# A change to a kernel

A Trainium2 kernel in raw Bass. Each change is traced through the code before it is run; then its result is given, and at the end why.

## The inputs

The reference program's inputs, by name, type and shape:

~~~text
L0_attn_x: float32 [4, 1024, 256]
L0_attn_w_attn: float32 [256, 768]
L0_attn_w_proj: float32 [256, 256]
L0_ffn_wqkv: float32 [2, 256, 1536]
L0_ffn_q_scale: float32 [2, 64]
L0_ffn_k_scale: float32 [2, 64]
L0_ffn_wo: float32 [2, 512, 256]
L0_ffn_ln_g: float32 [2, 256]
L0_ffn_ln_b: float32 [2, 256]
L0_ffn_w1: float32 [2, 256, 1364]
L0_ffn_b1: float32 [2, 1364]
L0_ffn_w2: float32 [2, 682, 256]
L0_ffn_b2: float32 [2, 256]
L1_attn_Wq: float32 [256, 256]
L1_attn_bq: float32 [256]
L1_attn_Wk: float32 [256, 256]
L1_attn_bk: float32 [256]
L1_attn_Wv: float32 [256, 256]
L1_attn_bv: float32 [256]
L1_attn_Wu: float32 [256, 256]
L1_attn_bu: float32 [256]
L1_attn_Wo: float32 [256, 256]
L1_attn_bo: float32 [256]
L1_attn_ln_w: float32 [256]
L1_attn_ln_b: float32 [256]
L1_ffn_W1: float32 [1024, 256]
L1_ffn_b1: float32 [1024]
L1_ffn_W2: float32 [256, 1024]
L1_ffn_b2: float32 [256]
~~~

## The kernel

This version passes the check below. Parts that the changes do not touch are left out, as marked.

~~~python
from contextlib import ExitStack
import numpy as np
import concourse.bass as bass
from concourse import mybir
F32 = mybir.dt.float32
F32R = mybir.dt.float32r
BF16 = mybir.dt.bfloat16
ALU = mybir.AluOpType
ACT = mybir.ActivationFunctionType
AX = mybir.AxisListType
P = 128
B, N, D = 4, 1024, 256
TB = N // P
NT = B * TB
KD = D // P
DEPTH = 2
NRUN = 2 * DEPTH
HEADS, DH = 8, 64
# ... lines 19 to 21 left out
CH = -(-HID // P)
HTAIL = HID - (CH - 1) * P
TAILG = 64
U = 4
# ... lines 26 to 28 left out
BIG = 3.0e38
W1_MAIN = (CH - 1) * P
W1_PIECES = ((W1_MAIN, HID, W1_MAIN), (0, 0, W1_MAIN), (2 * W1_MAIN, W1_MAIN, HTAIL), (2 * W1_MAIN + TAILG, HID + W1_MAIN, HTAIL))
KW = 192
# ... lines 33 to 35 left out
CF = FF // P
HALF = CF // 2
RING = 4
LAST0 = (CH - 1) * GRP * NRUN
# ... lines 40 to 50 stand in the diff
    inv = (f(1.0) / np.power(f(10000.0), half / f(DH))).astype(f)
    t = np.arange(N, dtype=f)
    fr = t[:, None] * inv[None, :]
    fr = np.concatenate([fr, fr], -1)
    base = (half + f(0.4 * DH)) / f(1.4 * DH)
# ... lines 56 to 58 left out
    sign = np.concatenate([-np.ones(DH // 2, f), np.ones(DH // 2, f)])
    cos, sin = np.cos(fr).astype(f), np.sin(fr).astype(f)
    tabs = [-SCALE * cos * sc, -SCALE * sin * sc * sign, cos / sc, sin / sc * sign]
    rot = np.stack([a.astype(f).reshape(TB, P, DH).transpose(1, 0, 2) for a in tabs], 1)
# ... lines 63 to 81 left out
def build(nc, a, out):
    ctx = ExitStack()
    with ctx:
        scope = [ctx]
        def sb(name, shape, dt=F32):
            return scope[-1].enter_context(nc.sbuf_tensor(name, shape, dt))
        def sem(name):
            return ctx.enter_context(nc.semaphore(name))
# ... lines 90 to 93 left out
        bank = [ctx.enter_context(nc.psum_tensor(f"bank{i}", [P, 512], F32))[:, :] for i in range(2)]
        scores = ctx.enter_context(nc.psum_tensor("scores", [P, 3 * 512], F32))
        bank += [scores[:, 512 * i:512 * (i + 1)] for i in range(3)]
        bank.append(ctx.enter_context(nc.psum_tensor("bank5", [P, 512], F32))[:, :])
        pair_bank = ctx.enter_context(nc.psum_tensor("pair_bank", [P, 2 * 512], F32))
# ... lines 99 to 133 left out
        s_raw, s_raw2, s_small = sem("raw"), sem("raw2"), sem("small")
        s_prepA, s_prepB, s_prepV, s_prepP = sem("prepA"), sem("prepB"), sem("prepV"), sem("prepP")
# ... lines 136 to 144 left out
        ss, rn = sb("ss", [P, 16]), [sb(f"rn{i}", [P, 16]) for i in range(U)]
# ... lines 146 to 148 left out
        nm = [sb(f"nmax{i}", [P, HEADS]) for i in range(2)]
        sums = [sb(f"sums{i}", [P, HEADS]) for i in range(2)]
        Pb = [sb(f"prob{i}", [P, 2 * KW]) for i in range(NG)]
# ... lines 152 to 254 left out
        s_ld = [sem(f"s_ld{i}") for i in range(U)]
        s_st = [sem(f"s_st{i}") for i in range(U)]
        s_stb = sem("s_stb")
        s_vs = [sem(f"s_vs{i}") for i in range(U)]
        s_x = [sem(f"s_x{i}") for i in range(2)]
# ... lines 260 to 266 stand in the diff
        s_dvAG, s_plRV, s_dvXN, s_peTR, s_acHI, s_dvLO = sem("s_dvAG"), sem("s_plRV"), sem("s_dvXN"), sem("s_peTR"), sem("s_acHI"), sem("s_dvLO")
        s_dvGH, s_peG, s_peA, s_acU, s_dvHD, s_xxHH = sem("s_dvGH"), sem("s_peG"), sem("s_peA"), sem("s_acU"), sem("s_dvHD"), sem("s_xxHH")
        s_dvHL, s_peW2, s_dvYB, s_peHF, s_sHB, s_mdvY = sem("s_dvHL"), sem("s_peW2"), sem("s_dvYB"), sem("s_peHF"), sem("s_sHB"), sem("s_mdvY")
        s_lndvST, s_lndvAG, s_lnplRV, s_lndvXN, s_lnsST = sem("s_lndvST"), sem("s_lndvAG"), sem("s_lnplRV"), sem("s_lndvXN"), sem("s_lnsST")
        z_dvST, z_dvAG, z_plRV, z_acXN, z_peTR, z_acHT = sem("z_dvST"), sem("z_dvAG"), sem("z_plRV"), sem("z_acXN"), sem("z_peTR"), sem("z_acHT")
        z_dvHT, z_peQK, z_peV, z_acRL, z_acEX, z_dvQK = sem("z_dvHT"), sem("z_peQK"), sem("z_peV"), sem("z_acRL"), sem("z_acEX"), sem("z_dvQK")
        z_acV, z_peTQ, z_acTQ, z_peAT, z_dvAT, z_peNU = sem("z_acV"), sem("z_peTQ"), sem("z_acTQ"), sem("z_peAT"), sem("z_dvAT"), sem("z_peNU")
        z_peDL, z_acSC, z_acCY, z_dvDN, z_dvRC, z_dvY = sem("z_peDL"), sem("z_acSC"), sem("z_acCY"), sem("z_dvDN"), sem("z_dvRC"), sem("z_dvY")
        z_peTY, z_acTY, z_dvTY, z_pePR, z_dvX, z_plLB = sem("z_peTY"), sem("z_acTY"), sem("z_dvTY"), sem("z_pePR"), sem("z_dvX"), sem("z_plLB")
        z_dvYS, z_dvYA, z_plYR, z_acYN = sem("z_dvYS"), sem("z_dvYA"), sem("z_plYR"), sem("z_acYN")
        z_peTK, z_acTK, z_peYB = sem("z_peTK"), sem("z_acTK"), sem("z_peYB")
        s_acHH = sem("s_acHH")
        g_peKV, g_dvKV, g_acK, g_peKK, g_dvC, g_peQ = sem("g_peKV"), sem("g_dvKV"), sem("g_acK"), sem("g_peKK"), sem("g_dvC"), sem("g_peQ")
        g_acQ, g_peO, g_dvS2, g_dvA2, g_acO, g_plR2 = sem("g_acQ"), sem("g_peO"), sem("g_dvS2"), sem("g_dvA2"), sem("g_acO"), sem("g_plR2")
        g_peU, g_acXN, g_plO, g_dvU = sem("g_peU"), sem("g_acXN"), sem("g_plO"), sem("g_dvU")
        g_plBO = sem("g_plBO")
# ... lines 283 to 289 stand in the diff
                      z_dvHT, z_peQK, z_peV, z_acRL, z_acEX, z_dvQK, z_acV, z_peTQ, z_acTQ, z_peAT, z_dvAT, z_peNU,
                      z_peDL, z_acSC, z_acCY, z_dvDN, z_dvRC, z_dvY, z_peTY, z_acTY, z_dvTY, z_pePR, z_dvX, z_plLB,
                      z_dvYS, z_dvYA, z_plYR, z_acYN, z_peTK, z_acTK, z_peYB, g_peKV, g_dvKV,
                      g_acK, g_peKK, g_dvC, g_peQ, g_acQ, g_peO, g_dvS2, g_dvA2, g_acO, g_plR2, g_peU, g_acXN, g_plO,
                      g_dvU, g_plBO]
# ... lines 295 to 301 stand in the diff
            return bank[5]
        EARLY_AT = (NT + 7, NT + 9, NT + 11)
        EARLY = len(EARLY_AT)
        SLOTS = range(-2, NT + TB + 6)
        def tensor_program(e):
# ... lines 307 to 309 left out
            def inside(T):
                return not isinstance(T, int) or 0 <= T < NT
# ... lines 312 to 320 left out
            for x in everything[0::2]:
                e.sem_inc(x, OFF)
# ... lines 323 to 336 left out
            def pass_A(run, ffn_first):
# ... lines 338 to 346 left out
                def qT_read(T):
                    e.wait_ge(s_acKT[0], R0 + T + 1 + OFF)
                def kT_read(T):
                    e.wait_ge(s_acKT[1], R0 + T + 1 + OFF)
                def hT_read(T):
                    e.wait_ge(s_dvHT, R0 + T + 1 + OFF)
                def y_read(T):
                    e.wait_ge(s_dvY, R0 + T + 1 + OFF)
                def ht(T, u):
# ... lines 356 to 362 stand in the diff
                def proj(o, u, c0, n):
                    for k in range(KD):
                        w = (slice(None), k, slice(c0, c0 + n))
                        lt = slice(k * P, (k + 1) * P)
# ... lines 367 to 370 left out
                def qk_(T, u, j):
                    G = R0 + T
                    early = isinstance(T, int) and T < 3
                    e.wait_ge(s_dvHT, G + 1 + OFF)
                    if j == 0 and not early:
                        qT_read(T - 2)
                    elif j == 0 and T == (1 if run == DEPTH else 2):
# ... lines 378 to 384 stand in the diff
                    G = R0 + T
                    e.wait_ge(s_dvHT, G + 1 + OFF)
                    if isinstance(T, int) and T == 0:
                        e.wait_ge(s_prepB, need['B'] + (2 if run else 4) + OFF)
                        if run == DEPTH:
                            q_read(0)
                    elif isinstance(T, int) and T == 1:
                        kT_read(0)
                    elif isinstance(T, int) and T == 2:
# ... lines 394 to 397 left out
                def tr_(T, u, j):
                    G = R0 + T
                    e.wait_ge(s_plAD[0] if j == 0 else s_dvQN, G + 1 + OFF)
# ... lines 401 to 416 left out
                def sc_(T, u):
                    G = R0 + T
                    r = u % 2
                    e.wait_ge(s_acKT[0], G + 1 + OFF)
                    e.wait_ge(s_acKT[1], G + 1 + OFF)
                    for g in range(NG):
                        e.wait_ge(s_acPT[g], G + OFF)
                    e.sem_inc(s_passed, 1)
                    for n, (odd, even, piece) in enumerate(SCORE_ORDER):
                        if n == 5:
                            e.wait_ge(s_peSB, G + 1 + OFF)
                            e.sem_inc(s_passed, 1)
                        for half_ in range(2):
                            for h in (odd, even):
                                i = h // 4
                                m0, l0 = SCORE_AT[h] + DH * i, SCORE_AT[h] + P * (1 - i)
                                pp = slice(DH * (h % 2), DH * (h % 2) + DH)
                                c = h // 2
                                rows = slice(DH * half_, DH * half_ + DH)
                                queries = qT[r][pp, c * P + DH * half_:c * P + DH * half_ + DH]
                                if piece == 0:
                                    keys = kT[pp, c, (u - 1 + half_) % U, :]
                                    o = scores[rows, m0:m0 + P]
                                else:
                                    keys = kT[pp, c, (u - half_) % U, rows]
                                    o = scores[rows, l0:l0 + DH]
                                opens = piece == 0 and h in (1, 4, 5)
# ... lines 444 to 458 stand in the diff
                    i.then_inc(s_pePT[gi], 1)
                def pv_(T, u):
                    G = R0 + T
                    for g in range(NG):
                        e.wait_ge(s_acPT[g], G + 1 + OFF)
                    e.wait_ge(s_acV, G + 1 + OFF)
# ... lines 465 to 470 stand in the diff
                    keys = (V[before_], V[u], Vleft[u % 2][0], Vleft[1 - u % 2][1])
                    def product(gi, i, x, rows, start):
                        h = PAIRS[gi][i]
                        cols = slice(DH * (h % 2), DH * (h % 2) + DH)
# ... lines 475 to 491 stand in the diff
                    if inside(T - 1):
                        y_read(T - 1)
                    for c in range(KI):
                        lt = slice(c * P, (c + 1) * P)
                        i = three(projected, OTh[:, lt], OTl[:, lt], wo_h[:, c, :], wo_l[:, c, :], c == 0, c == KI - 1)
                    i.then_inc(s_peWO, 1)
                def slot(T, u):
                    if inside(T):
                        sc_(T, u)
                    if inside(T - 1):
# ... lines 502 to 523 stand in the diff
                    for u in range(U):
                        slot(U * it + u, u)
                def begin():
                    ht(0, 0)
                    e.wait_ge(s_prepV, need['V'] + 1 + OFF)
                    qk_(0, 0, 1)
                    ht(1, 1)
# ... lines 531 to 534 left out
                    ht(2, 2)
# ... lines 536 to 613 left out
            def ffn(pas, cb, l0, final=False, next_loads=None, more=False, follow=None):
# ... lines 615 to 636 left out
                def piece(n, c, par):
# ... lines 638 to 753 left out
            def linear_attention():
                ready = {}
                def ht(T, u):
                    r = u % 2
                    e.wait_ge(z_acXN, T + 1 + OFF)
                    e.wait_ge(z_acV, T + OFF)
                    for k in range(KD):
                        i = e.transpose(bank[1][:, k * P:(k + 1) * P], Xn0[r][:, k * P:(k + 1) * P], identf)
                    i.then_inc(z_peTR, 1)
# ... lines 763 to 789 left out
                def sc_(T, u):
                    r = u % 2
                    e.wait_ge(z_acTQ, T + 1 + OFF)
                    e.wait_ge(z_acTK, T + 1 + OFF)
                    e.wait_ge(z_dvAT, 4 * T + OFF)
                    if T == 0:
                        e.wait_ge(s_prepB, ready['B'] + OFF)
                        e.wait_ge(s_dvYB, U * GRP * DEPTH + OFF)
                    for c in range(4):
                        for g in range(4):
                            rg = slice(32 * g, 32 * g + 32)
                            i = e.matmul(bank[4 + g][:, c * P:(c + 1) * P], lin_kT(T)[rg, c, :], lin_qT(T)[rg, c, :], start=True, stop=True)
                    i.then_inc(z_peAT, 1)
# ... lines 803 to 1021 left out
            first, early, rest = ffn(NRUN + 1, CH * GRP * NRUN + CF * GRP, False, True)
# ... lines 1023 to 1030 left out
        def scalar_program(e):
# ... lines 1032 to 1034 left out
            def inside(T):
                return not isinstance(T, int) or 0 <= T < NT
# ... lines 1037 to 1043 left out
            for x in everything[1:61:2]:
                e.sem_inc(x, OFF)
            e.dma_start(rot[:, :, :, :].rearrange('p a t d -> p (a t d)'), a['c_rot']).then_inc(s_small, 16)
            for i, name in enumerate(('L0_ffn_q_scale', 'L0_ffn_k_scale')):
                e.dma_start(scales[:, i * DH:(i + 1) * DH], a[name][bass.ds(0, 1), :].to_broadcast([P, DH])).then_inc(s_small, 16)
            for x in everything[61::2]:
                e.sem_inc(x, OFF)
# ... lines 1051 to 1081 left out
            def pass_A(run):
                R0 = NT * run
                def ht(T, u):
                    e.wait_ge(s_peHT, R0 + T + 1 + OFF)
                    e.activation(hTh[u % 2][:, :], input_bank(run, T)[:, 0:D], ACT.Copy).then_inc(s_acHT, 1)
# ... lines 1087 to 1091 left out
                def v_(T, u):
                    G = R0 + T
                    e.wait_ge(s_peV, G + 1 + OFF)
                    e.wait_ge(s_pePV[0], G - 2 + OFF)
                    e.wait_ge(s_pePV[1], G - 2 + OFF)
                    e.activation(V[u][:, :], v_bank(run, T), ACT.Copy).then_inc(s_acV, 1)
                def tr_(T, u, j):
                    r = u % 2
                    o = qT[r][:, :] if j == 0 else kT[:, :, u, :]
# ... lines 1101 to 1137 stand in the diff
                        v_(T + 2, (u + 2) % U)
# ... lines 1139 to 1153 stand in the diff
                def begin():
                    ht(0, 0)
                    if run:
# ... lines 1157 to 1161 left out
                    ht(1, 1)
# ... lines 1163 to 1228 left out
            def w1_piece(i):
                W1 = raw[:, 0:KD * 2 * HID].rearrange('p (k n) -> p k n', k=KD)
                d0, s0, n = W1_PIECES[i]
                if i == 2:
                    e.wait_ge(s_prepV, need['V'] + OFF)
                e.activation(w1_h[:, :, d0:d0 + n], W1[:, :, s0:s0 + n], ACT.Copy).then_inc(s_prepA, 1)
# ... lines 1235 to 1254 left out
            def ffn(pas, cb, l0, final=False, next_loads=None, more=False, follow=None):
# ... lines 1256 to 1258 left out
                def tr(n, par):
# ... lines 1260 to 1262 left out
                    for k in range(KD):
                        e.wait_ge(s_peTR, 2 * G + k + 1 + OFF)
                        if l0 and not behind:
                            e.activation(gF[k][:, :], bank[k][:, :], ACT.Identity, bias=vec[:, 4 + k:5 + k], scale=vec[:, k:k + 1]).then_inc(s_acHI, 1)
# ... lines 1267 to 1278 left out
                def piece(n, c):
# ... lines 1280 to 1287 left out
                    if l0:
                        e.wait_ge(s_dvHD, ci - 1 + OFF)
                        e.activation(gate[p2][0:m, :], bg[gp, :], ACT.Gelu, bias=bias1[gp, CH + c:CH + c + 1]).then_inc(s_acU, 1)
                    else:
                        e.wait_ge(s_dvHL, ci - 1 + OFF)
                        e.activation(hid[p2][:, :], bg[:, :], ACT.Relu, bias=bias2[:, c:c + 1]).then_inc(s_acU, 1)
# ... lines 1294 to 1297 left out
                def size(W, i):
                    e.activation(rot[:, :, :, :].rearrange('p a t d -> p (a t d)'), W, ACT.Abs, accum_out=thr[:, i:i + 1]).then_inc(s_prepA, 1)
# ... lines 1300 to 1357 left out
            def linear_attention():
                def tile(buf, T):
                    return flat(buf[:, bass.ds(T, 1), :])
                def xn(T, u):
# ... lines 1362 to 1364 left out
                    e.activation(Xn0[r][:, :], tile(X, T), ACT.Identity, bias=nm0[:, r:r + 1], scale=rv0[:, r:r + 1]).then_inc(z_acXN, 1)
# ... lines 1366 to 1369 left out
                def ht(T, u):
                    r = u % 2
                    e.wait_ge(z_peTR, T + 1 + OFF)
                    e.activation(lin_h(T)[0][:, :], bank[1][:, 0:D], ACT.Copy).then_inc(z_acHT, 1)
# ... lines 1374 to 1459 left out
            def gated_attention():
# ... lines 1461 to 1468 left out
                def xn(T):
# ... lines 1470 to 1472 left out
                    e.activation(Xn1[T % 2][:, :], X[:, T, :], ACT.Identity, bias=nm1[:, x:x + 1], scale=rv1[:, x:x + 1]).then_inc(g_acXN, 1)
# ... lines 1474 to 1481 left out
                def q(g, c):
# ... lines 1483 to 1485 left out
                    e.activation(q1[:, c, x0:x0 + U * P], bank[4][:, :], ACT.Relu, bias=vec[:, c:c + 1]).then_inc(g_acQ, 1)
                def o_(T):
# ... lines 1488 to 1490 left out
                    e.activation(o1[x][:, :], bank[6 + T % 2][:, 0:D], ACT.Identity, bias=nm2[:, x:x + 1], scale=rv2[:, x:x + 1]).then_inc(g_acO, 1)
# ... lines 1492 to 1525 left out
            first, early, rest = ffn(NRUN + 1, CH * GRP * NRUN + CF * GRP, False, True)
# ... lines 1527 to 1533 left out
        def vector_program(e):
# ... lines 1535 to 1537 left out
            def inside(T):
                return not isinstance(T, int) or 0 <= T < NT
# ... lines 1540 to 1556 left out
            def ln_stats(n):
# ... lines 1558 to 1564 left out
                e.sem_inc(s_passed, 1)
# ... lines 1566 to 1568 left out
            def ln_norm(n):
                r = n if isinstance(n, int) and n < 2 else 0
                e.wait_ge(s_lnplRV, 2 * n + 4 + OFF)
                e.sem_inc(s_passed, 1)
# ... lines 1573 to 1575 left out
            def first_stats(part):
# ... lines 1577 to 1581 left out
                e.sem_inc(s_passed, 1)
# ... lines 1583 to 1585 left out
            def first_norm_rows(part):
                e.wait_ge(s_lnplRV, 2 * part + 2 + OFF)
                e.sem_inc(s_passed, 1)
# ... lines 1589 to 1611 left out
            def ffn_stats(pas, l0, n, u0=0, u1=U):
# ... lines 1613 to 1615 left out
                elif pas == NRUN and u0 == 0:
                    e.wait_ge(s_mdvY, 2 * GRP + 2 * n + 2 + OFF)
                    e.sem_inc(s_passed, 1)
# ... lines 1619 to 1624 left out
                e.sem_inc(s_passed, 1)
# ... lines 1626 to 1628 left out
            def pass_A(run, finish, ffn_norm, ffn_first):
                R0 = NT * run
                def ht(T, u):
                    e.wait_ge(s_acHT, R0 + T + 1 + OFF)
                    e.tensor_tensor(hTl[u % 2][:, :], input_bank(run, T)[:, 0:D], hTh[u % 2][:, :].bitcast(F32), ALU.subtract).then_inc(s_dvHT, 1)
# ... lines 1634 to 1637 left out
                def qk_(T, u, j):
# ... lines 1639 to 1645 left out
                    hf = DH // 2
# ... lines 1647 to 1649 left out
                    e.tensor_tensor(o2_[:, :, 0:hf], x_[:, :, hf:DH], tab(2 * j + 1, 0, hf), ALU.mult)
                    e.tensor_tensor(o2_[:, :, hf:DH], x_[:, :, 0:hf], tab(2 * j + 1, hf, DH), ALU.mult).then_inc(s_dvRT[j], 1)
# ... lines 1652 to 1656 left out
                def sum_(T, u, j):
# ... lines 1658 to 1660 left out
                    e.tensor_reduce(ss[:, j * HEADS:(j + 1) * HEADS], heads(half(u, j)), AX.X, ALU.add).then_inc(s_dvSS[j], 1)
                def norm_(T, u, j):
                    G = R0 + T
# ... lines 1664 to 1693 stand in the diff
                    e.wait_ge(s_acOT, G + 1 + OFF)
                    e.tensor_tensor(OTl[:, :].rearrange('p (a c) -> p a c', a=2), numerator, OTh[:, :].bitcast(F32).rearrange('p (a c) -> p a c', a=2), ALU.subtract).then_inc(s_dvOT, 1)
                def wo_(T, u):
                    G = R0 + T
                    e.wait_ge(s_peWO, G + 1 + OFF)
                    e.tensor_tensor(tile(Y, T), projected, tile(Y, T), ALU.add).then_inc(s_dvY, 1)
                def extra(it, u):
                    last = isinstance(it, int) and it == NIT - 1
                    if last and u == U - 2:
                        ffn_stats(run, True, 0)
                    if run == 0 and u == 1 and not (isinstance(it, int) and it > GRP - 3):
                        ln_norm(it + 2)
                    if run == 0 and u == U - 2 and not (isinstance(it, int) and it > GRP - 4):
                        ln_stats(it + 3)
                def slot(T, u):
# ... lines 1709 to 1718 stand in the diff
                    if inside(T):
                        rs_(T, u, 1)
                    if inside(T + 1):
                        norm_(T + 1, (u + 1) % U, 1)
                    if inside(T + 3):
                        ht(T + 3, (u + 3) % U)
                    if inside(T + 2):
                        sum_(T + 2, (u + 2) % U, 1)
                    if inside(T - 1):
                        ot_(T - 1, (u - 1) % U)
# ... lines 1729 to 1831 left out
            def w1_piece(i):
                W1 = raw[:, 0:KD * 2 * HID].rearrange('p (k n) -> p k n', k=KD)
                d0, s0, n = W1_PIECES[i]
# ... lines 1835 to 1837 left out
                e.tensor_tensor(w1_l[:, :, d0:d0 + n], W1[:, :, s0:s0 + n], w1_h[:, :, d0:d0 + n].bitcast(F32), ALU.subtract).then_inc(s_prepV, 1)
# ... lines 1839 to 1858 left out
            def ffn(pas, cb, l0, final=False, next_loads=None, more=False, follow=None):
# ... lines 1860 to 1889 left out
                def gated_piece(n, c):
# ... lines 1891 to 1901 left out
                    e.scalar_tensor_tensor(hid[p2][0:m, :], (bg if tail else ba)[0:m, :], bias1[0:m, c:c + 1], gate[p2][0:m, :], ALU.add, ALU.mult).then_inc(s_dvHD, 1)
# ... lines 1903 to 1923 left out
                def w2_(n, par, u0, u1):
                    G = G0 + n
                    acc = (bank[6], bank[7]) if l0 or par == 0 else (bank[3], bank[5])
                    for u in range(u0, u1):
# ... lines 1928 to 1930 left out
                        if l0:
                            e.tensor_tensor(v, o, v, ALU.add).then_inc(s_dvYB, 1)
# ... lines 1933 to 2024 left out
            def linear_attention():
# ... lines 2026 to 2038 left out
                def ht(T, u):
                    r = u % 2
                    e.wait_ge(z_acHT, T + 1 + OFF)
                    e.tensor_tensor(lin_h(T)[1][:, :], bank[1][:, 0:D], lin_h(T)[0][:, :].bitcast(F32), ALU.subtract).then_inc(z_dvHT, 1)
# ... lines 2043 to 2149 left out
            def gated_attention():
# ... lines 2151 to 2172 left out
                def kv(T):
                    e.wait_ge(g_peKV, T + 1 + OFF)
                    e.wait_ge(g_peKK, T - 1 + OFF)
                    e.tensor_tensor(kvb[T % 2][:, :], bank[1 + T % 2][:, :], bkv, ALU.add).then_inc(g_dvKV, 1)
                def u_(T):
                    e.wait_ge(g_peU, T + 1 + OFF)
                    e.wait_ge(g_plO, 2 * T - 2 + OFF)
                    e.tensor_tensor(u1[T % 2][:, :], bank[5][:, 0:D], burow, ALU.add).then_inc(g_dvU, 1)
                def clamp(b):
# ... lines 2182 to 2192 left out
                    e.tensor_tensor(pos[:, :], pos[:, :], neg[:, :], ALU.add).then_inc(g_dvC, 1)
# ... lines 2194 to 2202 left out
                def y_(T):
# ... lines 2204 to 2208 left out
                    e.tensor_tensor(y1[T % 2][:, :], y1[T % 2][:, :], ulb[:, T % UR, :], ALU.add).then_inc(z_dvY, 1)
# ... lines 2210 to 2212 left out
                def pr(T):
                    e.wait_ge(z_pePR, NT + T + 1 + OFF)
                    e.wait_ge(g_plBO, T + 1 + OFF)
                    e.tensor_tensor(X[:, T, :], bank[5][:, 0:D], X[:, T, :], ALU.add).then_inc(z_dvX, 1)
# ... lines 2217 to 2270 left out
            stats_, norm, first, early, rest = ffn(NRUN + 1, CH * GRP * NRUN + CF * GRP, False, True)
# ... lines 2272 to 2286 left out
        def gpsimd_program(e):
# ... lines 2288 to 2290 left out
            def inside(T):
                return not isinstance(T, int) or 0 <= T < NT
# ... lines 2293 to 2307 left out
            def first_rstd(part):
                u = slice(0, 1) if part == 0 else slice(1, U)
                e.wait_ge(s_lndvAG, part + 1 + OFF)
                e.tensor_tensor(rstd[0][:, u], meanvar[0][:, u, 1], eps[:, u], ALU.add).then_inc(s_lnplRV, 1)
                e.wait_ge(s_lnplRV, 2 * part + 1 + OFF)
                e.tensor_tensor(rstd[0][:, u], rstd[0][:, u], mhalf[:, u], ALU.pow).then_inc(s_lnplRV, 1)
            def ln_rstd(n):
                r = n if isinstance(n, int) and n < 2 else 0
                e.wait_ge(s_lndvAG, n + 2 + OFF)
                e.tensor_tensor(rstd[r][:, :], meanvar[r][:, :, 1], eps[:, 0:U], ALU.add).then_inc(s_lnplRV, 1)
# ... lines 2318 to 2326 left out
            def rotary(i):
                j, part, hf = i // 3, i % 3, DH // 2
                sc_ = scales[:, j * DH:(j + 1) * DH]
                c_, s_ = (rot[:, 2 * j, :, :], rot[:, 2 * j + 1, :, :])
                if part == 0:
                    e.tensor_tensor(c_, c_, sc_.unsqueeze(1).to_broadcast([P, TB, DH]), ALU.mult).then_inc(s_prepB, 1)
                elif part == 1:
                    e.tensor_tensor(s_[:, :, 0:hf], s_[:, :, 0:hf], sc_[:, hf:DH].unsqueeze(1).to_broadcast([P, TB, hf]), ALU.mult).then_inc(s_prepB, 1)
                else:
                    e.tensor_tensor(s_[:, :, hf:DH], s_[:, :, hf:DH], sc_[:, 0:hf].unsqueeze(1).to_broadcast([P, TB, hf]), ALU.mult).then_inc(s_prepB, 1)
# ... lines 2337 to 2372 left out
            def ffn_stats(pas, l0, n):
                G = GRP * pas + n
                e.wait_ge(s_dvAG, G + 1 + OFF)
                e.tensor_tensor(rv[:, :], mv[:, :, 1], eps[:, 0:U], ALU.add).then_inc(s_plRV, 1)
                e.wait_ge(s_plRV, 2 * G + 1 + OFF)
                e.tensor_tensor(rv[:, :], rv[:, :], mhalf[:, 0:U], ALU.pow).then_inc(s_plRV, 1)
            def pass_A(run):
                R0 = NT * run
                def half(u, j):
                    return qk[u % 2][:, j * INNER:(j + 1) * INNER]
                def pow_(T, u):
# ... lines 2384 to 2391 stand in the diff
                    e.tensor_tensor(rn[u][:, :], ss[:, :], mhalf[:, :], ALU.pow).then_inc(s_plRN, 1)
                def add_(T, u, j):
                    G = R0 + T
                    e.wait_ge(s_dvSS[j], G + 1 + OFF)
                    e.wait_ge(s_dvRT[j], G + 1 + OFF)
                    w = slice(j * INNER, (j + 1) * INNER)
                    e.tensor_tensor(half(u, j), t1[:, w], t2[:, w], ALU.add).then_inc(s_plAD[j], 1)
                def pn_(T, u, gi):
                    G = R0 + T
                    e.wait_ge(s_dvRS[gi // 2], G + 1 + OFF)
# ... lines 2402 to 2409 stand in the diff
                    e.tensor_copy(mask0, masksel[:, bass.ds(odd, 1), :].rearrange('p a k -> p (a k)')).then_inc(s_plM0, 1)
                def extra(it, u):
                    last = isinstance(it, int) and it == NIT - 1
                    if u == 1 and (not last):
                        mask_of(it + 1)
                    if run == 0 and u == U - 1 and not (isinstance(it, int) and it > GRP - 4):
                        ln_rstd(it + 3)
                if run:
                    mask_of(0)
                def slot(T, u):
                    if inside(T + 1):
                        add_(T + 1, (u + 1) % U, 1)
# ... lines 2422 to 2431 stand in the diff
                    for u in range(U):
                        slot(U * it + u, u)
                        extra(it, u)
# ... lines 2435 to 2503 left out
            def ffn(pas, cb, l0, final=False, next_loads=None, more=False, follow=None):
# ... lines 2505 to 2518 left out
                def merge(n):
# ... lines 2520 to 2522 left out
                    e.wait_ge(s_mdvY, 2 * GRP * (pas // DEPTH) + 2 * n + 1 + OFF)
                    e.tensor_tensor(flat(v), flat(v), flat(w), ALU.add).then_inc(s_mdvY, 1)
# ... lines 2525 to 2559 left out
            def linear_attention():
# ... lines 2561 to 2572 left out
                def deviation(rv, nm, mv, done, earlier):
                    e.tensor_tensor(rv, mv[:, :, 1], eps[:, 0:1], ALU.add).then_inc(done, 1)
                    e.tensor_scalar(nm, mv[:, :, 0], -1.0, None, ALU.mult).then_inc(done, 1)
# ... lines 2576 to 2578 left out
                    e.tensor_tensor(nm, nm, rv, ALU.mult).then_inc(done, 1)
# ... lines 2580 to 2604 left out
                def slots(merge):
                    e.wait_ge(s_peG, CH * GRP * DEPTH + OFF)
# ... lines 2607 to 2630 left out
            def gated_attention():
# ... lines 2632 to 2639 left out
                def deviation(rv, nm, mv, n, done, before):
                    e.tensor_tensor(rv, mv[:, :, 1], eps[:, 0:n], ALU.add).then_inc(done, 1)
                    e.tensor_scalar(nm, mv[:, :, 0], -1.0, None, ALU.mult).then_inc(done, 1)
# ... lines 2643 to 2707 left out
            def inside(T):
                return not isinstance(T, int) or 0 <= T < NT
# ... lines 2710 to 3032 left out
~~~

## The check

Each version is built for the chip and then run in the instruction-level simulator with its race detector on. The run must end, and the outputs must be finite and agree with the reference within bounds. A version can fail by a data race, a semaphore race, a deadlock, NaN or inf, wrong values, a read of memory that it has not written, or a refusal by the build. The simulator fills memory that was never written with NaN and refuses most reads of bytes that still belong to an earlier tile.

## Change 1, to the kernel above

~~~diff
--- before.py
+++ after.py
@@ -40,11 +40,12 @@
 OFF = 16
 ZEROS = 48
 LATE = 2 * TB
-PAIRS = [(0, 4), (1, 5), (2, 6), (3, 7)]
+PAIRS = [(0, 4), (2, 6), (1, 5), (3, 7)]
 NG = len(PAIRS)
+EXP_ORDER = (((0, 1), (1, 1), (0, 0), (1, 0)), ((2, 0), (3, 0), (2, 1), (3, 1)))
 SCORE_AT = (384, 768, 576, 1344, 0, 960, 192, 1152)
 SCORE_ORDER = ((1, 4, 0), (1, 4, 1), (5, 6, 1), (5, 6, 0), (7, 0, 0), (7, 0, 1), (3, 2, 0), (3, 2, 1))
-TURN_BANK = (3, 2, 2, 4)
+TURN_BANK = (2, 3, 4, 2)
 def shape_constants():
     f = np.float32
     half = np.arange(0, DH, 2, dtype=f)
@@ -260,7 +261,7 @@
         s_passed = ctx.enter_context(nc.semaphore("s_passed"))
         s_peHT, s_acHT, s_dvHT, s_peV, s_acV, s_plRN = sem("s_peHT"), sem("s_acHT"), sem("s_dvHT"), sem("s_peV"), sem("s_acV"), sem("s_plRN")
         s_peQK, s_acSQ, s_dvRT, s_dvSS, s_plAD, s_peKT, s_acKT = ([sem(f"{x}{j}") for j in "qk"] for x in ("s_peQK", "s_acSQ", "s_dvRT", "s_dvSS", "s_plAD", "s_peKT", "s_acKT"))
-        s_dvQN, s_peS, s_peSB = sem("s_dvQN"), sem("s_peS"), sem("s_peSB")
+        s_dvQN, s_peS, s_peSA, s_peSB = sem("s_dvQN"), sem("s_peS"), sem("s_peSA"), sem("s_peSB")
         s_dvMX, s_acEX, s_plPN, s_pePT, s_acPT = ([sem(f"{x}{g}") for g in range(NG)] for x in ("s_dvMX", "s_acEX", "s_plPN", "s_pePT", "s_acPT"))
         s_pePV, s_dvRS = ([sem(f"{x}{h}") for h in range(2)] for x in ("s_pePV", "s_dvRS"))
         s_acOT, s_dvOT, s_peWO, s_dvY, s_plM0, s_dvST = sem("s_acOT"), sem("s_dvOT"), sem("s_peWO"), sem("s_dvY"), sem("s_plM0"), sem("s_dvST")
@@ -283,7 +284,7 @@
         everything = [s_prepV, *s_x, s_raw, s_lndvST, s_lndvAG, s_lnplRV, s_lndvXN, s_lnsST, s_prepA, s_prepB, s_small, s_raw2,
                       *s_ld, s_prepP, s_stb, *s_vs, *s_st,
                       s_peHT, s_acHT, s_dvHT, s_peV, s_acV, s_plRN, *s_peQK, *s_acSQ, *s_dvRT, *s_dvSS, *s_plAD, s_dvQN, *s_peKT,
-                      *s_acKT, s_peS, s_peSB, *s_dvMX, *s_acEX, *s_plPN, *s_pePT, *s_acPT, *s_pePV, *s_dvRS,
+                      *s_acKT, s_peS, s_peSA, s_peSB, *s_dvMX, *s_acEX, *s_plPN, *s_pePT, *s_acPT, *s_pePV, *s_dvRS,
                       s_acOT, s_dvOT, s_peWO, s_dvY, s_plM0, s_dvST, s_dvAG, s_plRV, s_dvXN, s_peTR, s_acHI, s_dvLO,
                       s_dvGH, s_peG, s_peA, s_acU, s_dvHD, s_xxHH, s_acHH, s_dvHL, s_peW2, s_dvYB, s_peHF, s_sHB, s_mdvY,
                       z_dvST, z_dvAG, z_plRV, z_acXN, z_peTR, z_acHT,
@@ -295,7 +296,9 @@
         def spare(run, T):
             return run != DEPTH and isinstance(T, int) and 1 <= T < 3
         def input_bank(run, T):
-            return bank[2 + T] if spare(run, T) else bank[1]
+            if spare(run, T):
+                return bank[2 + T]
+            return bank[1] if isinstance(T, int) and T < 3 else bank[6][:, 2 * P:4 * P]
         def v_bank(run, T):
             return bank[0] if run == DEPTH and isinstance(T, int) and T == 0 else bank[5]
         def k_turn_bank():
@@ -356,7 +359,7 @@
                     G = R0 + T
                     e.wait_ge(s_ld[u], 32 * ((G - u) // U + 1) + OFF)
                     into = input_bank(run, T)
-                    if not spare(run, T) and not (isinstance(T, int) and T == 0):
+                    if run == DEPTH and isinstance(T, int) and 1 <= T < 3:
                         k_read(T - 1)
                     e.transpose(into[:, 0:P], H[u][:, 0:P], identf)
                     e.transpose(into[:, P:D], H[u][:, P:D], identf).then_inc(s_peHT, 1)
@@ -378,7 +381,7 @@
                         qT_read(0)
                     elif j == 0 and T > 0:
                         q_read(T - 1)
-                    elif j == 1 and spare(run, T):
+                    elif j == 1 and (not early or spare(run, T)):
                         k_read(T - 1)
                     proj(bank[j], u, INNER * j, INNER).then_inc(s_peQK[j], 1)
                 def v_(T, u):
@@ -444,15 +447,18 @@
                                 ins = e.matmul(o, queries, keys, start=opens, stop=True, skip_group_check=True)
                                 if half_ == 1 and h == 5 and piece == 1:
                                     ins.then_inc(s_peSB, 1)
+                                if half_ == 1 and h == 0 and piece == 0:
+                                    ins.then_inc(s_peSA, 1)
                     ins.then_inc(s_peS, 1)
                 def pt_(T, u, gi):
                     G = R0 + T
                     b_ = bank[TURN_BANK[gi]]
                     e.wait_ge(s_plPN[gi], G + 1 + OFF)
-                    if gi == 1:
-                        e.wait_ge(s_dvMX[2], G + 1 + OFF)
-                    if gi == 2:
-                        e.wait_ge(s_acPT[1], G + 1 + OFF)
+                    if gi == 0:
+                        e.wait_ge(s_dvMX[2], 2 * G + 2 + OFF)
+                        e.wait_ge(s_dvMX[3], 2 * G + 2 + OFF)
+                    if gi == 3:
+                        e.wait_ge(s_acPT[0], G + 1 + OFF)
                     e.transpose(b_[:, 0:P], Pb[gi][:, 0:P], identf)
                     e.transpose(b_[:, P:2 * P], Pb[gi][:, 2 * P:3 * P], identf)
                     i = e.transpose(b_[:, 2 * P:3 * P], Pb[gi][:, P:2 * P], identf)
@@ -465,6 +471,8 @@
                     e.wait_ge(s_dvOT, G + OFF)
                     if inside(T - 2):
                         y_read(T - 2)
+                    if inside(T + 3):
+                        e.wait_ge(s_dvHT, G + 4 + OFF)
                     e.wait_ge(s_vs[u], 64 * ((G - u) // U + 1) + OFF)
                     e.sem_inc(s_passed, 1)
                     before_ = (u - 1) % U
@@ -475,17 +483,17 @@
                         o0 = (h // 2 % 2) * P + DH * (x % 2)
                         p0 = (i if x < 2 else 2) * P + DH * (x % 2)
                         return e.matmul(bank[6 + i][cols, o0:o0 + DH], keys[x][rows, h * DH:(h + 1) * DH], PTs[gi][rows, p0:p0 + DH], start=start, stop=x < 2, skip_group_check=True)
-                    for hf in range(2):
+                    for n in range(2):
                         for x in (2, 3):
-                            for g in range(2):
+                            for gi in (n, n + 2):
                                 for i in range(2):
-                                    product(2 * hf + g, i, x, slice(DH * i, DH * i + DH), hf == 0 and x == 2)
-                    for hf in range(2):
+                                    product(gi, i, x, slice(DH * i, DH * i + DH), n == 0 and x == 2)
+                    for n in range(2):
                         for i in range(2):
                             for x in (0, 1):
-                                for g in range(2):
-                                    ins = product(2 * hf + g, i, x, slice(0, P), False)
-                        ins.then_inc(s_pePV[hf], 1)
+                                for gi in (n, n + 2):
+                                    ins = product(gi, i, x, slice(0, P), False)
+                        ins.then_inc(s_pePV[n], 1)
                 def wo_(T, u):
                     G = R0 + T
                     e.wait_ge(s_dvOT, G + 1 + OFF)
@@ -502,22 +510,22 @@
                         pv_(T - 1, (u - 1) % U)
                     if inside(T - 2):
                         wo_(T - 2, (u - 2) % U)
+                    if inside(T + 3):
+                        ht(T + 3, (u + 3) % U)
                     if inside(T + 1):
                         tr_(T + 1, (u + 1) % U, 0)
                     if inside(T + 2):
                         v_(T + 2, (u + 2) % U)
-                    if inside(T + 3):
-                        ht(T + 3, (u + 3) % U)
                     if inside(T):
+                        pt_(T, u, 0)
                         pt_(T, u, 1)
-                        pt_(T, u, 0)
                     if inside(T + 1):
                         tr_(T + 1, (u + 1) % U, 1)
                     if inside(T + 3):
                         qk_(T + 3, (u + 3) % U, 0)
                     if inside(T):
+                        pt_(T, u, 2)
                         pt_(T, u, 3)
-                        pt_(T, u, 2)
                     if inside(T + 3):
                         qk_(T + 3, (u + 3) % U, 1)
                 def iteration(it):
@@ -1101,37 +1109,34 @@
                     src = bank[0] if j == 0 else k_turn_bank().rearrange('p (c k) -> p c k', c=KI)
                     e.wait_ge(s_peKT[j], R0 + T + 1 + OFF)
                     e.activation(o, src, ACT.Copy).then_inc(s_acKT[j], 1)
-                def sc_(T, u, gi):
+                def sc_(T, u, hf):
                     G = R0 + T
                     r = u % 2
-                    e.wait_ge(s_dvMX[gi], G + 1 + OFF)
-                    for i in range(2):
+                    for n, (gi, i) in enumerate(EXP_ORDER[hf]):
                         x = 2 * gi + i
                         pb = Pb[gi][:, i * KW:(i + 1) * KW]
-                        ins = e.activation(pb, pb, ACT.Exp, bias=nm[r][:, x:x + 1], scale=-1.0, accum_out=sums[r][:, x:x + 1])
-                    ins.then_inc(s_acEX[gi], 1)
+                        e.wait_ge(s_dvMX[gi], 2 * G + 1 + n // 2 + OFF)
+                        e.activation(pb, pb, ACT.Exp, bias=nm[r][:, x:x + 1], scale=-1.0, accum_out=sums[r][:, x:x + 1]).then_inc(s_acEX[gi], 1)
                 def pt_(T, u, gi):
                     G = R0 + T
                     b_ = bank[TURN_BANK[gi]]
                     e.wait_ge(s_pePT[gi], G + 1 + OFF)
-                    e.wait_ge(s_pePV[gi // 2], G + OFF)
+                    e.wait_ge(s_pePV[gi % 2], G + OFF)
                     e.activation(PTs[gi][:, :], b_[:, 0:2 * KW], ACT.Copy).then_inc(s_acPT[gi], 1)
                 def ot_(T, u):
                     G = R0 + T
                     e.wait_ge(s_pePV[0], G + 1 + OFF)
                     e.wait_ge(s_pePV[1], G + 1 + OFF)
                     e.wait_ge(s_peWO, G + OFF)
+                    if inside(T + 4):
+                        e.wait_ge(s_dvHT, G + 5 + OFF)
                     e.activation(OTh[:, :].rearrange('p (a c) -> p a c', a=2), numerator, ACT.Copy).then_inc(s_acOT, 1)
                 def slot(T, u):
                     if inside(T + 2):
                         qk_(T + 2, (u + 2) % U, 1)
                     if inside(T):
+                        sc_(T, u, 0)
                         sc_(T, u, 1)
-                        sc_(T, u, 0)
-                        sc_(T, u, 3)
-                        sc_(T, u, 2)
-                    if inside(T - 1):
-                        ot_(T - 1, (u - 1) % U)
                     if inside(T + 1):
                         tr_(T + 1, (u + 1) % U, 0)
                     if inside(T + 2):
@@ -1139,15 +1144,17 @@
                     if inside(T + 3):
                         ht(T + 3, (u + 3) % U)
                     if inside(T):
+                        pt_(T, u, 0)
                         pt_(T, u, 1)
-                        pt_(T, u, 0)
                     if inside(T + 1):
                         tr_(T + 1, (u + 1) % U, 1)
+                    if inside(T - 1):
+                        ot_(T - 1, (u - 1) % U)
                     if inside(T + 3):
                         qk_(T + 3, (u + 3) % U, 0)
                     if inside(T):
+                        pt_(T, u, 2)
                         pt_(T, u, 3)
-                        pt_(T, u, 2)
                 def iteration(it):
                     for u in range(U):
                         slot(U * it + u, u)
@@ -1664,30 +1671,33 @@
                     e.wait_ge(s_plRN, 2 * G + 2 + OFF)
                     e.wait_ge(s_plAD[j], G + 1 + OFF)
                     e.tensor_tensor(heads(half(u, j)), heads(half(u, j)), rn[u][:, j * HEADS:(j + 1) * HEADS].unsqueeze(2).to_broadcast([P, HEADS, DH]), ALU.mult).then_inc(s_dvQN, 1)
-                def sc_(T, u, gi):
+                def sc_(T, u):
                     G = R0 + T
                     r = u % 2
                     m = mask0 if u == 0 else mask1
-                    e.wait_ge(s_peS, G + 1 + OFF)
+                    e.wait_ge(s_peSA, G + 1 + OFF)
                     e.sem_inc(s_passed, 1)
                     e.wait_ge(s_plRN, 2 * G + 2 + OFF)
                     e.sem_inc(s_passed, 1)
-                    e.wait_ge(s_pePT[gi], G + OFF)
-                    e.sem_inc(s_passed, 1)
+                    for g in range(NG):
+                        e.wait_ge(s_pePT[g], G + OFF)
+                        e.sem_inc(s_passed, 1)
                     if u == 0:
                         e.wait_ge(s_plM0, GRP * run + T // U + 1 + OFF)
                         e.sem_inc(s_passed, 1)
-                    for i in range(2):
+                    for n, (gi, i) in enumerate(EXP_ORDER[0] + EXP_ORDER[1]):
+                        if n == 2:
+                            e.wait_ge(s_peS, G + 1 + OFF)
+                            e.sem_inc(s_passed, 1)
                         x = 2 * gi + i
                         h = PAIRS[gi][i]
                         w = slice(i * KW, (i + 1) * KW)
                         s0 = SCORE_AT[h]
-                        ins = e.tensor_tensor_reduce(Pb[gi][:, w], scores[:, s0:s0 + KW], m[:, DH:] if i == 0 else m[:, 0:KW], rn[u][:, h:h + 1], BIG, ALU.add, ALU.min, nm[r][:, x:x + 1])
-                    ins.then_inc(s_dvMX[gi], 1)
+                        e.tensor_tensor_reduce(Pb[gi][:, w], scores[:, s0:s0 + KW], m[:, DH:] if i == 0 else m[:, 0:KW], rn[u][:, h:h + 1], BIG, ALU.add, ALU.min, nm[r][:, x:x + 1]).then_inc(s_dvMX[gi], 1)
                 def rs_(T, u, hf):
                     G = R0 + T
-                    e.wait_ge(s_acEX[2 * hf], G + 1 + OFF)
-                    e.wait_ge(s_acEX[2 * hf + 1], G + 1 + OFF)
+                    e.wait_ge(s_acEX[2 * hf], 2 * G + 2 + OFF)
+                    e.wait_ge(s_acEX[2 * hf + 1], 2 * G + 2 + OFF)
                     e.reciprocal(rs[:, 4 * hf:4 * hf + 4], sums[u % 2][:, 4 * hf:4 * hf + 4]).then_inc(s_dvRS[hf], 1)
                 def ot_(T, u):
                     G = R0 + T
@@ -1709,10 +1719,7 @@
                     if inside(T + 2):
                         sum_(T + 2, (u + 2) % U, 0)
                     if inside(T):
-                        sc_(T, u, 1)
-                        sc_(T, u, 0)
-                        sc_(T, u, 3)
-                        sc_(T, u, 2)
+                        sc_(T, u)
                         rs_(T, u, 0)
                     if inside(T + 2):
                         qk_(T + 2, (u + 2) % U, 1)
@@ -2384,8 +2391,8 @@
                     G = R0 + T
                     e.wait_ge(s_dvSS[0], G + 1 + OFF)
                     e.wait_ge(s_dvSS[1], G + 1 + OFF)
-                    e.wait_ge(s_dvMX[2], G - 3 + OFF)
-                    e.wait_ge(s_dvMX[3], G - 3 + OFF)
+                    e.wait_ge(s_dvMX[2], 2 * G - 6 + OFF)
+                    e.wait_ge(s_dvMX[3], 2 * G - 6 + OFF)
                     e.sem_inc(s_passed, 1)
                     e.tensor_scalar(ss[:, :], ss[:, :], 1e-24, None, ALU.max).then_inc(s_plRN, 1)
                     e.wait_ge(s_plRN, 2 * G + 1 + OFF)
@@ -2402,8 +2409,8 @@
                     pair = Pb[gi][:, :].rearrange('p (h k) -> p h k', h=2)
                     e.tensor_tensor(pair, pair, rs[:, 2 * gi:2 * gi + 2].unsqueeze(2).to_broadcast([P, 2, KW]), ALU.mult).then_inc(s_plPN[gi], 1)
                 def mask_of(it):
-                    e.wait_ge(s_dvMX[2], NT * run + U * it - U + 1 + OFF)
-                    e.wait_ge(s_dvMX[3], NT * run + U * it - U + 1 + OFF)
+                    e.wait_ge(s_dvMX[2], 2 * (NT * run + U * it - U + 1) + OFF)
+                    e.wait_ge(s_dvMX[3], 2 * (NT * run + U * it - U + 1) + OFF)
                     odd = it - 2 * (it // 2)
                     if not isinstance(odd, int):
                         odd = nc.s_assert_within(odd, 0, 1, skip_runtime_bounds_check_because='the remainder of a division by two')
@@ -2422,10 +2429,10 @@
                     if inside(T + 2):
                         add_(T + 2, (u + 2) % U, 0)
                     if inside(T):
+                        pn_(T, u, 0)
                         pn_(T, u, 1)
-                        pn_(T, u, 0)
+                        pn_(T, u, 2)
                         pn_(T, u, 3)
-                        pn_(T, u, 2)
                     if inside(T + 2):
                         pow_(T + 2, (u + 2) % U)
                 def iteration(it):
~~~

### Trace

1. The diff in order.
 - Constants: `PAIRS` swaps pairs 1 and 2. `EXP_ORDER` is new. `TURN_BANK` becomes (2, 3, 4, 2).
 - Semaphores: `s_peSA` is created and put into `everything` after `s_peS`.
 - `input_bank`: tiles from 3 on move from bank 1 to `bank[6][:, 256:512]`.
 - PE: `ht` loses `k_read` for tiles from 3 on and `qk_` j=1 gains it. `sc_` gains an `s_peSA` increment. `pt_` waits change. `pv_` gains an `s_dvHT` wait and pairs n with n+2. `ht` moves ahead of `tr_`.
 - ACT: exps run in `EXP_ORDER`, `pt_` waits `s_pePV[gi % 2]`, and `ot_` gains a wait and moves later.
 - DVE: one `sc_` with eight reductions, two `s_dvMX[gi]` increments per tile. `rs_` waits 2G+2.
 - Pool: `pow_` and `mask_of` counts double; `pn_` order changes.

2. Score columns against banks. Banks 2, 3, 4 are score columns 0-511, 512-1023, 1024-1535. Heads 4 (0-191) and 6 (192-383) lie in bank 2. Head 0 (384-575) crosses 2/3, heads 2 and 1 lie in bank 3, head 5 (960-1151) crosses 3/4, and heads 7 and 3 lie in bank 4.

3. Can DVE read bank 2 while PE still writes it? DVE starts at `s_peSA` G+1 with (0,1)=head 4 and (1,1)=head 6. The increment sits on head 0, piece 0, half 1, which is entry n=4 of `SCORE_ORDER`. Both pieces of heads 4 and 6 are entries 0 to 3. Head 0 piece 0 writes 384-511, still bank 2. What follows: head 0 piece 1 at l0=384+128=512 (bank 3), head 7 piece 1 at 1152, heads 3 and 2 in banks 4 and 3. No later write enters bank 2, and the Trainium skill's PSUM page says matmuls complete in program order. From n=2 DVE waits `s_peS`. Closed to the column.

4. Counts of `s_dvMX` and `s_acEX`. DVE order is (0,1),(1,1),(0,0),(1,0),(2,0),(3,0),(2,1),(3,1). ACT waits 2G+1+n//2: for G=0, n=0,1 need 1 and n=2,3 need 2, and each gi's second entry is at n=2 or 3 in both halves. ACT never reads a half not yet written. `rs_` waits 2G+2 on semaphores 2hf and 2hf+1, so all four sums of its slice are there. `pow_` needs tile G-4 read: 2(G-4)+2 = 2G-6, as written. `mask_of(it)` needs tile NT*run+U*(it-1): its count is 2*(that+1), as written. At G=0 the `pow_` value is 10, below OFF, met by the single increment of 16.

5. Indexing under the new pairs. `x = 2*gi+i` is used alike for `nm`, `sums` and `rs`. The mask depends only on i, and i=0 still means a head below 4. `rn` and `SCORE_AT` go by h. `pn_` waits `s_dvRS[gi // 2]`, whose columns 4hf..4hf+3 are gi 2hf and 2hf+1. Consistent.

6. `pv_`. n=0 uses gi 0 and 2, heads (0,4) and (1,5); n=1 uses (2,6) and (3,7). That is the old head sequence. Start falls on heads 0, 4, 1, 5 with x=2, one per bank and partition half, before columns 128-255 are touched, so no partial sum loses its bits. ACT `pt_` waits `s_pePV[gi % 2]`, which is the increment after the last read of `PTs[gi]`.

7. Turn banks. gi 0 waits `s_dvMX[2]` and `[3]` at 2G+2; DVE's last entries are (2,1),(3,1), so all score reads are over before any of banks 2, 3, 4 is overwritten. gi 3 shares bank 2 with gi 0 and waits `s_acPT[0]` G+1. PE `sc_` waits all four `s_acPT` at G. No overlap.

8. Bank 6 with the input. Is anything else reading or writing it when PE `ht(T+3)` writes columns 256-511 in slot T? `pv_(T-1)` just before waited `s_dvOT` for tile T-2, and `s_dvHT` (T-1)+4, so input tile T+2 has been read. ACT `ot_(T-1)` waits `s_dvHT` (T-1)+5 = T+4, so `ht(T+3)` was written and read by ACT and DVE first. DVE `ot_` follows `s_acOT`. The next `pv_(T)` waits `s_dvHT` T+4. Numerator columns end at 128+64+64=256, so bytes are disjoint. First trip: slot 0 writes tile 3; `pv_(0)` in slot 1 waits count 4. Last: `ht(31)` in slot 28; `pv_(28)` tests `inside(31)`, and `pv_(29)` has no such wait and needs none.

9. First use of bank 6 in a later run. FFN accumulates in `bank[6], bank[7]`. `ht(3)` comes after `sc_(0)`, which waits `s_acKT` for tile 0, fed by DVE `norm_` through `s_dvQN`. `sc_(0)` itself overwrites bank 3, the other FFN accumulator, on the same chain. How the FFN tail interleaves is left out.

10. Where `projected` lies is left out. In bank 6's upper half it would clash with `ht`; the printed lines show neither that nor the opposite. The y waits in `pv_` fit the upper half of bank 7 equally.

11. Bank 1. `qk_` j=1 for T≥3 now waits `k_read(T-1)`. Tiles 1 and 2 keep it in `ht` for run 2 and in `qk_` for the spare runs. Tile 3's projection also waits `s_dvHT` 4. A symbolic T takes bank 6 on all three engines, and it always stands for T+3≥3.

12. Does the earlier `ht` overwrite a live hT? Tile T+3 shares a slot with T+1, whose `v_` was in PE slot T-1 and whose `qk_` was earlier still; `s_peHT` orders both.

13. Deadlock. PE slot T: sc, pv(T-1), wo(T-2), ht(T+3), tr, v, pt0, pt1, tr, qk, pt2, pt3, qk. ACT `ot_(T-1)` needs pv(T-1), wo(T-2) and DVE `ht(T+3)`. DVE reaches that after `rs_(T,1)`, fed by ACT exps, and `norm_(T+1,1)`. ACT's `tr_(T+1,1)` needs the same norm, and PE gets there after pt0/pt1, fed by `s_dvRS[0]`. DVE `ot_` then frees PE slot T+1. No circle.

14. `everything` shifts by one from index 49, moving OFF increments between PE and ACT. Each semaphore still gets exactly one, before either engine's work. About 154 entries.

15. Forecast: every printed count and bank handover closes. The riskiest access is the input transpose in bank 6, closed by the `s_dvHT` waits in `pv_` and `ot_`; what remains is the unseen place of `projected` and unseen users of the doubled counts. A pass is expected.

Verdict before the run: it passes the check (chance of passing: 80 in 100).

### Result

The version passed the check. It also gave the right result on a Trainium2 chip.

## Why change 1 passed

A near version failed with a data race:

~~~text
PsumBankConflict: PSUM bank conflict (core 0): Activation READ(pair_bank) and the earlier DVE READ(pair_bank) both use PSUM bank 6, partitions 0-31, and nothing orders them: the earlier instruction is DVE instruction #112 and engine Activation is only synchronized with DVE instructions through #111.
Prior Instruction I-22976 : DVE TensorTensor wait:S[s_acHT]>=21 out=[dt.float32r@hT_lo0_set:[[256, 128], [1, 256]]] in=[dt.float32@pair_bank_set+256:[[1024, 128], [1, 256]], dt.float32@hT_hi0_set:[[256, 128], [1, 256]]] op=AluOpType.subtract  update:S[s_dvHT]++1
[cut]
~~~

From that version to this one:

~~~diff
--- before.py
+++ after.py
@@ -1130,5 +1130,5 @@
                     e.wait_ge(s_peWO, G + OFF)
                     if inside(T + 4):
-                        e.wait_ge(s_peHT, G + 5 + OFF)
+                        e.wait_ge(s_dvHT, G + 5 + OFF)
                     e.activation(OTh[:, :].rearrange('p (a c) -> p a c', a=2), numerator, ACT.Copy).then_inc(s_acOT, 1)
                 def slot(T, u):
~~~

The easiest place to break is physical bank 6. `input_bank` now puts input tiles from 3 on into `bank[6][:, 2 * P:4 * P]`, while columns 0 to 255 of that bank hold half of the attention numerator. The bytes are disjoint, but the bank is shared.

In slot T, DVE reads the input of tile T+3 there, and ACT reads the numerator of tile T-1 in `ot_`. The line that keeps them apart is `e.wait_ge(s_dvHT, G + 5 + OFF)` in ACT's `ot_`.

The near version waited `s_peHT` there, which proves only that PE's transpose had finished. Its message names a DVE subtract reading `pair_bank_set+256` after `S[s_acHT]>=21`. With OFF 16 that is count 5, tile 4, and its `s_dvHT` increment is the one awaited by `ot_` of tile 0. The ACT instruction is not printed in full; it is likely that `ot_`.

The rule comes from the message, and the Trainium skill's PSUM page agrees: two engines may not use one bank and quadrant together, even both reading or at different columns. On the PE side, `pv_` waits `s_dvHT` at G + 4 before writing the bank; a version without that wait was not run. Before the change these inputs used bank 1.

The trace in hindsight. The forecast was right, and step 8 decided it: "`ot_(T-1)` waits `s_dvHT` (T-1)+5 = T+4", so tile T+3 has been read by DVE before ACT reads bank 6. That is exactly what the near version lacked.

Step 14 is false in "before either engine's work": ACT issues three `dma_start` calls, one for `rot` and two for `scales`, before `everything[61::2]`. `s_peSA`, index 49, is in the earlier batch, and the count of 154 is exact.

Step 9 is wrong to call bank 3 "the other FFN accumulator" there: `w2_` takes `bank[6], bank[7]` whenever `l0` is true, and `pass_A` prepares its FFN with `ffn_stats(run, True, 0)`. Banks 3 and 5 serve only where `l0` is false and `par` is not 0.

Steps 9 and 10 rested on left-out lines: the FFN tail and the place of `projected`. The pass shows no fault from either in the simulated run, nor from unseen users of the doubled `s_dvMX` and `s_acEX` counts; it does not show where `projected` lies.

To carry over. When a change moves a buffer into unused columns of a PSUM bank that other engines use, check every pair of engines on that bank, reads against reads included, and check that for each pair the waits prove the last read finished, not only the producer's write.
